# A change to a kernel

A Trainium2 kernel in Tile for eight cores. Each change is traced through the code before it is run; then its result is given, and at the end why.

## The reference

~~~python
import numpy as np
import jax
import jax.numpy as jnp
def _softmax(x, axis=-1):
    return jax.nn.softmax(x, axis=axis)
def _gelu(x):
    return jax.nn.gelu(x, approximate=True)
def _silu(x):
    return jax.nn.silu(x)
def _sigmoid(x):
    return jax.nn.sigmoid(x)
def _layernorm(x, axis=-1, eps=1e-05):
    m = jnp.mean(x, axis=axis, keepdims=True)
    v = jnp.var(x, axis=axis, keepdims=True)
    return (x - m) / jnp.sqrt(v + eps)
def _scatter_add(tgt, idx, src, axis=0):
    return tgt.at[idx].add(src)
def _segment_sum(src, seg, n):
    return jax.ops.segment_sum(src, seg, n)
kernel_name = 'mk_seq_preln_d1_jaxref_r8_7f64cf'
def setup_float32(seed: int=0):
    np.random.seed(seed)
    _w = jnp.asarray
    def _L0_attn_setup():
        import jax, jax.numpy as jnp
        import numpy as np
        B, S, D, H = (2, 256, 256, 16)
        HD = D // H
        def _alibi_slopes(num_heads):
            ratio = 2.0 ** (-8.0 / num_heads)
            return ratio ** jnp.arange(1, num_heads + 1, dtype=jnp.float32)
        key = jax.random.key(0)
        ks = jax.random.split(key, 9)
        sd = 1.0 / np.sqrt(D)
        inp = {'x': jax.random.normal(ks[0], (B, S, D), dtype=jnp.float32)}
        for i, name in enumerate(['Wq', 'Wk', 'Wv', 'Wo']):
            inp[name] = jax.random.normal(ks[1 + i], (D, D), dtype=jnp.float32) * sd
        for i, name in enumerate(['bq', 'bk', 'bv', 'bo']):
            inp[name] = jax.random.normal(ks[5 + i], (D,), dtype=jnp.float32) * 0.02
        return inp
    _L0_attn_in = _L0_attn_setup()
    def _L0_ffn_setup():
        import jax, jax.numpy as jnp
        import numpy as np
        EPS = 1e-08
        def _quantize(w):
            gamma = jnp.mean(jnp.abs(w))
            return jnp.clip(jnp.round(w / (gamma + EPS)), -1.0, 1.0)
        def _bitlinear(x, w):
            return jnp.matmul(x, _quantize(w).T)
        key = jax.random.key(0)
        k1, k2, k3, k4 = jax.random.split(key, 4)
        d, h = (256, 704)
        x = jax.random.normal(k1, (4, 256, d), dtype=jnp.float32)
        w1 = jax.random.normal(k2, (h, d), dtype=jnp.float32)
        w2 = jax.random.normal(k3, (h, d), dtype=jnp.float32)
        w3 = jax.random.normal(k4, (d, h), dtype=jnp.float32)
        return {'x': x, 'w1': w1, 'w2': w2, 'w3': w3}
    _L0_ffn_in = _L0_ffn_setup()
    _d = {'L0_attn_x': _L0_attn_in['x'], 'L0_attn_Wq': _L0_attn_in['Wq'], 'L0_attn_bq': _L0_attn_in['bq'], 'L0_attn_Wk': _L0_attn_in['Wk'], 'L0_attn_bk': _L0_attn_in['bk'], 'L0_attn_Wv': _L0_attn_in['Wv'], 'L0_attn_bv': _L0_attn_in['bv'], 'L0_attn_Wo': _L0_attn_in['Wo'], 'L0_attn_bo': _L0_attn_in['bo'], 'L0_ffn_w1': _L0_ffn_in['w1'], 'L0_ffn_w2': _L0_ffn_in['w2'], 'L0_ffn_w3': _L0_ffn_in['w3']}
    _x0 = _d['L0_attn_x']
    _d['L0_attn_x'] = jax.random.normal(jax.random.fold_in(jax.random.key(0), 1), (1, 2048, 256), dtype=_x0.dtype)
    del _x0
    return _d
def reference_float32(L0_attn_x, L0_attn_Wq, L0_attn_bq, L0_attn_Wk, L0_attn_bk, L0_attn_Wv, L0_attn_bv, L0_attn_Wo, L0_attn_bo, L0_ffn_w1, L0_ffn_w2, L0_ffn_w3):
    def _L0_attn_ref(x, Wq, bq, Wk, bk, Wv, bv, Wo, bo):
        import jax, jax.numpy as jnp
        import numpy as np
        B, S, D, H = (2, 256, 256, 16)
        HD = D // H
        def _alibi_slopes(num_heads):
            ratio = 2.0 ** (-8.0 / num_heads)
            return ratio ** jnp.arange(1, num_heads + 1, dtype=jnp.float32)
        b, s, d = x.shape
        def proj(W, bias):
            return (x @ W + bias).reshape(b, s, H, HD).transpose(0, 2, 1, 3)
        q, k, v = (proj(Wq, bq), proj(Wk, bk), proj(Wv, bv))
        scores = jnp.einsum('bhqd,bhkd->bhqk', q, k) / jnp.sqrt(jnp.float32(HD))
        distances = jnp.arange(1 - s, 1, dtype=jnp.float32)
        bias = _alibi_slopes(H)[None, :, None, None] * distances[None, None, None, :]
        scores = scores + bias
        causal = jnp.tril(jnp.ones((s, s), dtype=bool))[None, None]
        scores = jnp.where(causal, scores, jnp.finfo(scores.dtype).min)
        attn = jax.nn.softmax(scores, axis=-1)
        ctx = jnp.einsum('bhqk,bhkd->bhqd', attn, v)
        ctx = ctx.transpose(0, 2, 1, 3).reshape(b, s, d)
        return ctx @ Wo + bo
    def _L0_ffn_ref(x, w1, w2, w3):
        import jax, jax.numpy as jnp
        import numpy as np
        EPS = 1e-08
        def _quantize(w):
            gamma = jnp.mean(jnp.abs(w))
            return jnp.clip(jnp.round(w / (gamma + EPS)), -1.0, 1.0)
        def _bitlinear(x, w):
            return jnp.matmul(x, _quantize(w).T)
        x1 = _bitlinear(x, w1)
        x2 = _bitlinear(x, w2)
        hidden = jax.nn.sigmoid(x1) * x2
        return _bitlinear(hidden, w3)
    x = L0_attn_x
    x = x + _L0_attn_ref(_layernorm(x, axis=-1), L0_attn_Wq, L0_attn_bq, L0_attn_Wk, L0_attn_bk, L0_attn_Wv, L0_attn_bv, L0_attn_Wo, L0_attn_bo)
    x = x + _L0_ffn_ref(_layernorm(x, axis=-1), L0_ffn_w1, L0_ffn_w2, L0_ffn_w3)
    return x
_drawn_inputs = setup_float32
def setup_float32(seed=0):
    import zlib
    import numpy as np
    out = dict(_drawn_inputs(seed))
    spreads = {}
    factors = {'L0_attn_bq': 6.572, 'L0_attn_bk': 8.0}
    for name, (base, spread) in spreads.items():
        noise = np.random.default_rng([zlib.crc32(name.encode()), seed]).standard_normal(out[name].shape)
        drawn = base * np.exp(spread * noise) if base else spread * noise
        out[name] = jnp.asarray(drawn.astype(out[name].dtype))
    for name, factor in factors.items():
        out[name] = (out[name] * factor).astype(out[name].dtype)
    return out
def setup_inputs():
    return {k: jnp.asarray(v).astype(jnp.bfloat16) for k, v in setup_float32(0).items()}
def reference(**inputs):
    out = reference_float32(**{k: v.astype(jnp.float32) for k, v in inputs.items()})
    return jax.tree.map(lambda v: v.astype(jnp.bfloat16), out)
~~~

## The kernel

This version passes the check below.

~~~python
import contextlib
import numpy as np
import ml_dtypes
import concourse.bass as bass
from concourse import mybir
BF = mybir.dt.bfloat16
F32 = mybir.dt.float32
I32 = mybir.dt.int32
ALU = mybir.AluOpType
ACTF = mybir.ActivationFunctionType
AX = mybir.AxisListType
S, D, H, HD = 2048, 256, 16, 16
NCH, CH = 4, 512
FF = 704
GROUPS = [list(range(8))]
def input_shard_spec():
    return {}
def _split_bf16(v, n):
    out = []
    r = np.asarray(v, np.float64)
    for _ in range(n):
        a = r.astype(ml_dtypes.bfloat16)
        out.append(a)
        r = r - a.astype(np.float64)
    return out
def _tables():
    j = np.arange(S)
    ka = np.zeros((2, 2, 32, S), ml_dtypes.bfloat16)
    qa = np.zeros((8, 2, 2, 32, S), ml_dtypes.bfloat16)
    for e in (16, 17):
        ka[:, :, e] = 128 * (j // 128)
        ka[:, :, e + 2] = j % 128
    ka[:, :, 20:23] = 1.0
    for c in range(8):
        for h in range(2):
            s = np.float32(2.0 ** (-8.0 / H)) ** np.float32(2 * c + h + 1)
            shi, slo = _split_bf16(s, 2)
            su = float(shi) + float(slo)
            qa[c, :, h, 16] = qa[c, :, h, 18] = shi
            qa[c, :, h, 17] = qa[c, :, h, 19] = slo
            for k, part in enumerate(_split_bf16(-su * j, 3)):
                qa[c, :, h, 20 + k] = part
    ident = np.eye(128, dtype=np.float32)
    p = np.arange(128)
    tri = np.where(p[:, None] > p[None, :], -1e30, 0.0)
    cst = np.concatenate([ident, tri], 1).astype(ml_dtypes.bfloat16)
    return ka.reshape(128, S), qa.reshape(8, 128, S), cst
def kernel(tc, ins, outs):
    nc = tc.nc
    x = ins["L0_attn_x"][0]
    out = outs[0][0]
    ka_np, qa_np, cst_np = _tables()
    ka_d = nc.inline_tensor(ka_np, name="t_ka")
    qa_d = nc.inline_tensor(qa_np, name="t_qa")
    cst_d = nc.inline_tensor(cst_np, name="t_cst")
    pid = nc.partition_id()
    def own(ap):
        return ap[bass.ds(pid, 1)].squeeze(0)
    with contextlib.ExitStack() as st:
        con = st.enter_context(tc.tile_pool(name="con", bufs=1))
        wk = st.enter_context(tc.tile_pool(name="wk", bufs=2))
        pP = st.enter_context(tc.tile_pool(name="pP", bufs=5))
        psc = st.enter_context(tc.psum_pool(name="psc", bufs=3))
        pctx = st.enter_context(tc.psum_pool(name="pctx", bufs=1))
        pm = st.enter_context(tc.psum_pool(name="pm", bufs=1))
        def ct(shape, dt, name):
            return con.tile(shape, dt, name=name)
        xg = [ct([128, 2, 512], BF, f"xg{c}") for c in range(2)]
        xg2 = ct([128, 2, 2, 512], BF, "xg2")
        gsum = ct([1, 8, 4], F32, "gsum")
        w12g = ct([128, 8, 2, 2, 88], BF, "w12g")
        w3g = ct([128, 8, 6, 32], BF, "w3g")
        cA = ct([128, 2, 128], BF, "cA")
        cB = [ct([128, 2, 64], BF, f"cB{c}") for c in range(2)]
        oA = ct([128, 8, D], BF, "oA")
        oB = [ct([64, 8, D], BF, f"oB{c}") for c in range(2)]
        shared = [t[:] for t in [xg[1], xg2, gsum, w12g, w3g, cA, oA] + cB + oB]
        st.enter_context(tc.manual_schedule())
        cc = st.enter_context(tc.collective(replica_groups=GROUPS, sems=11, shared_outs=shared))
        sem = dict(zip(("x1", "x2", "ws", "w", "c0", "c1", "c2", "c3", "oA", "oB0", "oB1"), cc.sems))
        nc.scalar.preload_act_table_set("natural_log_exp_and_others")
        xo = [ct([128, D], BF, f"xo{a}") for a in range(2)]
        xown = own(x.rearrange("(c s p) d -> s c p d", s=8, p=64))
        xl = ct([128, 4, D], BF, "xl")
        nc.sync.dma_start(out=xl[:], in_=x[0:CH].rearrange("(t p) d -> p t d", p=128))
        nc.scalar.dma_start(out=xo[0][0:64], in_=xown[1])
        wst = ct([128, 3, 2, 32], BF, "wst")
        wsrc = [own(ins[n].rearrange("(k p) (s e) -> s p k e", p=128, s=8)) for n in ("L0_attn_Wq", "L0_attn_Wk", "L0_attn_Wv")]
        cst = ct([128, 256], BF, "cst")
        ident = cst[:, 0:128]
        tri = cst[:, 128:256]
        bst = ct([1, 2, 32], BF, "bst")
        ka = [ct([128, CH], BF, f"ka{c}") for c in range(NCH)]
        qa = [ct([128, CH], BF, f"qa{c}") for c in range(NCH)]
        qsrc = own(qa_d)
        def load_aug(c):
            nc.sync.dma_start(out=ka[c][:], in_=ka_d[:, c * CH:(c + 1) * CH])
            nc.sync.dma_start(out=qa[c][:], in_=qsrc[:, c * CH:(c + 1) * CH])
        w12s = ct([128, 2, D], BF, "w12s")
        w3s = ct([32, FF], BF, "w3s")
        for c2 in range(2):
            nc.sync.dma_start(out=xo[1][64 * c2:64 * c2 + 64], in_=xown[2 + c2])
        nc.scalar.dma_start(out=cst[:], in_=cst_d[:, :])
        nc.sync.dma_start(out=wst[:, 1], in_=wsrc[1])
        nc.sync.dma_start(out=wst[:, 0], in_=wsrc[0])
        for q, n in enumerate(("L0_attn_bq", "L0_attn_bk")):
            nc.sync.dma_start(out=bst[:, q], in_=own(ins[n].rearrange("(s o e) -> s o e", s=8, o=1)))
        load_aug(0)
        nc.sync.dma_start(out=wst[:, 2], in_=wsrc[2])
        for i, n in enumerate(("L0_ffn_w1", "L0_ffn_w2")):
            nc.sync.dma_start(out=w12s[0:88, i], in_=own(ins[n].rearrange("(s p) d -> s p d", s=8)))
        nc.sync.dma_start(out=w3s[:], in_=own(ins["L0_ffn_w3"].rearrange("(s p) f -> s p f", s=8)))
        load_aug(1)
        load_aug(2)
        nc.sync.dma_start(out=xo[0][64:128], in_=xown[0])
        wo = ct([128, 2, D], BF, "wo")
        for h in range(2):
            nc.sync.dma_start(out=wo[:, h], in_=ins["L0_attn_Wo"].rearrange("(r h e) d -> h r e d", r=8, h=2)[h])
        load_aug(3)
        bvt = ct([128, 2], BF, "bvt")
        for h in range(2):
            nc.sync.dma_start(out=bvt[:, h:h + 1], in_=ins["L0_attn_bv"].rearrange("(r h e o) -> h r e o", r=8, h=2, o=1)[h])
        bo = ct([1, D], BF, "bo")
        nc.sync.dma_start(out=bo[:], in_=ins["L0_attn_bo"].rearrange("(o d) -> o d", o=1))
        xB = ct([64, 2, D], BF, "xB")
        for c2 in range(2):
            nc.sync.dma_start(out=xB[:, c2], in_=xown[2 + c2])
        eps = ct([128, 1], F32, "eps")
        nc.gpsimd.memset(eps[:], 1e-5)
        wqk = ct([128, 2, 2, 2, 2, 32], BF, "wqk")
        nc.gpsimd.memset(wqk[:], 0.0)
        brow = ct([1, 2, 2, 2, 32], BF, "brow")
        nc.gpsimd.memset(brow[:], 0.0)
        vaug = [ct([128, 4, 2, 17], BF, f"vaug{c}") for c in range(NCH)]
        for c in range(NCH):
            nc.gpsimd.memset(vaug[c][:], 1.0)
        ones = ct([128, 128], BF, "ones")
        nc.gpsimd.memset(ones[:], 1.0)
        onesf = ct([128, 128], F32, "onesf")
        nc.gpsimd.memset(onesf[:], 1.0)
        wab = ct([128, 4], F32, "wab")
        nc.gpsimd.memset(wab[:], 0.0)
        QT = [ct([128, CH], BF, f"QT{c}") for c in range(NCH)]
        KT = [ct([128, CH], BF, f"KT{c}") for c in range(NCH)]
        bqk = ct([128, 2], F32, "bqk")
        xnTo = [ct([128, 2, 2, 64], BF, f"xnTo{a}") for a in range(2)]
        xnt = [ct([128, D], BF, f"xn{a}") for a in range(2)]
        stt = ct([128, 6, 6], F32, "stt")
        mv = ct([128, 6, 2], F32, "mv")
        rs = ct([128, 6, 2], F32, "rs")
        xnl = ct([128, 4, D], BF, "xnl")
        nmr = ct([128, 2], F32, "nmr")
        def stats(i, src):
            P = src.shape[0]
            nc.vector.bn_stats(out=stt[0:P, i], in_=src)
            nc.vector.bn_aggr(out=mv[0:P, i], in_=stt[0:P, i])
        def rstd(a, b):
            P = 64 if a == 4 else 128
            nc.scalar.activation(rs[0:P, a:b, 0], mv[0:P, a:b, 1], ACTF.Ln, bias=eps[0:P])
            nc.scalar.activation(rs[0:P, a:b, 1], rs[0:P, a:b, 0], ACTF.Exp, scale=-0.5)
        def apply(eng, i, src, dst):
            P = dst.shape[0]
            eng.tensor_scalar(out=dst, in0=src, scalar1=mv[0:P, i, 0:1], scalar2=rs[0:P, i, 1:2], op0=ALU.subtract, op1=ALU.mult)
        def ln_first():
            for t in range(4):
                stats(t, xl[:, t])
            rstd(0, 4)
            stats(4, xo[0][0:64])
            rstd(4, 5)
            apply(nc.vector, 0, xl[:, 0], xnl[:, 0])
            nc.vector.scalar_tensor_tensor(out=nmr[:], in0=mv[:, 2:4, 0], scalar=-1.0, in1=rs[:, 2:4, 1], op0=ALU.mult, op1=ALU.mult)
            apply(nc.vector, 1, xl[:, 1], xnl[:, 1])
            apply(nc.vector, 4, xo[0][0:64], xnt[0][0:64])
            for t in (2, 3):
                nc.scalar.activation(xnl[:, t], xl[:, t], ACTF.Identity, bias=nmr[:, t - 2:t - 1], scale=rs[:, t, 1:2])
            for q in (1, 0):
                for r in range(2):
                    nc.vector.tensor_scalar(out=wqk[:, q, :, r, :, 0:16], in0=wst[:, q].rearrange("p k (h e) -> p k h e", h=2), scalar1=0.25 if q == 0 else 1.0, scalar2=None, op0=ALU.mult)
                    nc.gpsimd.tensor_copy(out=brow[:, q, r, :, 0:16], in_=bst[:, q].rearrange("p (h e) -> p h e", h=2))
            stats(5, xo[1][:])
            rstd(5, 6)
            nc.scalar.preload_act_table_set("exp_and_others")
            tps = psc.tile([128, 2, 1024], BF, name="tpx", tag="sc")
            for t in range(4):
                for k in range(2):
                    nc.tensor.transpose(tps[:, k, t * 128:(t + 1) * 128], xnl[:, t, k * 128:(k + 1) * 128], ident)
                warm(1)
            for k in range(2):
                nc.vector.tensor_copy(out=xg[0][:, k], in_=tps[:, k, 0:512])
            bias_cols()
            warm(2)
            apply(nc.vector, 5, xo[1][:], xnt[1][:])
        def ln_send(a):
            P = (64, 128)[a]
            tp = pm.tile([128, 2, P], BF, name="tp", tag="m")
            for k in range(2):
                nc.tensor.transpose(tp[:, k], xnt[a][0:P, k * 128:(k + 1) * 128], ident[0:P, 0:P])
            if a == 0:
                nc.vector.tensor_copy(out=xnTo[0][:, 1], in_=tp[:])
                cc.remote_dma_broadcast_einops(xg[1][:], xnTo[0][:, 1], remote_sem=sem["x1"], repeat="R p k f -> S p k (R f)")
                cc.wait_inc(sem["x1"], 16, acquire=[xg[1][:]])
            else:
                nc.vector.tensor_copy(out=xnTo[1][:].rearrange("p c k r -> p k c r"), in_=tp[:].rearrange("p k (c r) -> p k c r", c=2))
                cc.remote_dma_broadcast_einops(xg2[:].rearrange("p c k r -> p (c k) r"), xnTo[1][:].rearrange("p c k r -> p (c k) r"), remote_sem=sem["x2"], repeat="R p k f -> S p k (R f)")
                cc.wait_inc(sem["x2"], 16, acquire=[xg2[:]])
        def xnT(c, k):
            return xg[c][:, k] if c < 2 else xg2[:, c - 2, k]
        def bias_cols():
            pb = pm.tile([128, 2], F32, name="pb", tag="m")
            for q in range(2):
                nc.tensor.matmul(pb[:, q:q + 1], lhsT=brow[:, q].rearrange("p a b c -> p (a b c)"), rhs=ones[0:1, 0:1], start=True, stop=True)
            nc.vector.tensor_scalar(out=bqk[:, 0:1], in0=pb[:, 0:1], scalar1=0.25, scalar2=None, op0=ALU.mult)
            nc.vector.tensor_copy(out=bqk[:, 1:2], in_=pb[:, 1:2])
        def proj_first():
            pk = psc.tile([128, 512], F32, name="pk", tag="sc")
            pq = psc.tile([128, 512], F32, name="pq", tag="sc")
            for t, aug in ((pk, ka[0]), (pq, qa[0])):
                nc.tensor.matmul(t[:], lhsT=ident, rhs=aug[:], start=True, stop=False)
            for k in range(2):
                for t, q in ((pk, 1), (pq, 0)):
                    nc.tensor.matmul(t[:], lhsT=wqk[:, q, k].rearrange("p a b c -> p (a b c)"), rhs=xnT(0, k), start=False, stop=(k == 1))
            for a, b in ((0, 128), (128, 512)):
                nc.scalar.activation(KT[0][:, a:b], pk[:, a:b], ACTF.Identity, bias=bqk[:, 1:2])
            nc.vector.tensor_scalar(out=QT[0][:], in0=pq[:], scalar1=bqk[:, 0:1], scalar2=None, op0=ALU.add)
        def proj(c, q):
            ps = pm.tile([128, 512], F32, name="psm", tag="m")
            for k in range(2):
                nc.tensor.matmul(ps[:], lhsT=wqk[:, q, k].rearrange("p a b c -> p (a b c)"), rhs=xnT(c, k), start=(k == 0), stop=(k == 1))
            dst, aug = (KT[c], ka[c]) if q else (QT[c], qa[c])
            nc.vector.scalar_tensor_tensor(out=dst[:], in0=ps[:], scalar=bqk[:, q:q + 1], in1=aug[:], op0=ALU.add, op1=ALU.add)
        def proj_v(c):
            pv = pm.tile([128, 4, 32], F32, name="pv", tag="m")
            for t in range(4):
                for k in range(2):
                    nc.tensor.matmul(pv[:, t], lhsT=xnT(c, k)[:, 128 * t:128 * t + 128], rhs=wst[:, 2, k], start=(k == 0), stop=(k == 1))
            nc.vector.tensor_copy(out=vaug[c][:, :, :, 0:16], in_=pv[:].rearrange("p t (h e) -> p t h e", h=2))
        wth = ct([128, 8], F32, "wth")
        I16 = mybir.dt.int16
        wa12 = ct([88, 2 * D], BF, "wa12")
        wa3 = ct([32, FF], BF, "wa3")
        def w_sum0():
            for d_, s_ in ((wa12[:], w12s[0:88].rearrange("p i d -> p (i d)")), (wa3[:], w3s[:])):
                nc.vector.tensor_scalar(out=d_.bitcast(I16), in0=s_.bitcast(I16), scalar1=0x7FFF, scalar2=None, op0=ALU.bitwise_and)
        def w_sum1():
            pa = pm.tile([128, 4], F32, name="pa", tag="m")
            for i in range(2):
                for k in range(2):
                    nc.tensor.matmul(pa[:, i:i + 1], lhsT=wa12[:, i * D + 128 * k:i * D + 128 * k + 128], rhs=ones[0:88, 0:1], start=(k == 0), stop=(k == 1), skip_group_check=True)
            for m in range(6):
                n = 128 if m < 5 else 64
                nc.tensor.matmul(pa[0:n, 2:3], lhsT=wa3[:, 128 * m:128 * m + n], rhs=ones[0:32, 0:1], start=(m == 0), stop=(m == 5), skip_group_check=True)
            nc.vector.tensor_copy(out=wab[:, 0:3], in_=pa[:, 0:3])
        def w_sum2():
            ps = pm.tile([1, 4], F32, name="ps1", tag="m")
            nc.tensor.matmul(ps[:], lhsT=onesf[:, 0:1], rhs=wab[:], start=True, stop=True)
            ws = ct([1, 4], F32, "ws")
            nc.vector.tensor_copy(out=ws[:], in_=ps[:])
            cc.remote_dma_broadcast_einops(gsum[:], ws[:], remote_sem=sem["ws"], repeat="R p f -> S p R f")
            cc.wait_inc(sem["ws"], 16, acquire=[gsum[:]])
        gsr = ct([1, 4], F32, "gsr")
        def w_thr0():
            nc.vector.tensor_reduce(out=gsr[:], in_=gsum[:].rearrange("p r f -> p f r"), axis=AX.X, op=ALU.add)
        def w_thr1():
            ps = pm.tile([128, 4], F32, name="ps2", tag="m")
            nc.tensor.matmul(ps[:], lhsT=onesf[0:1, :], rhs=gsr[:], start=True, stop=True)
            nc.vector.tensor_scalar(out=wth[:, 0:3], in0=ps[:, 0:3], scalar1=1.0 / (FF * D), scalar2=1e-8, op0=ALU.mult, op1=ALU.add)
            nc.vector.tensor_scalar(out=wth[:, 3:6], in0=wth[:, 0:3], scalar1=-0.5, scalar2=None, op0=ALU.mult)
            nc.vector.tensor_scalar(out=wth[:, 0:3], in0=wth[:, 0:3], scalar1=0.5, scalar2=None, op0=ALU.mult)
        w12q = ct([88, 2, D], BF, "w12q")
        w3q = ct([32, FF], BF, "w3q")
        w3r = ct([32, FF], BF, "w3r")
        tmp = ct([88, 2, D], BF, "wtmp")
        tmp3 = ct([32, FF], BF, "wtmp3")
        def w_quant(which):
            for i, (s_, t_, d_, P) in enumerate(((w12s[0:88, 0], tmp[:, 0], w12q[:, 0], 88), (w12s[0:88, 1], tmp[:, 1], w12q[:, 1], 88), (w3s[:], tmp3[:], w3r[:], 32))):
                if i not in which:
                    continue
                nc.vector.tensor_scalar(out=t_, in0=s_, scalar1=wth[0:P, 3 + i:4 + i], scalar2=None, op0=ALU.is_lt)
                nc.vector.scalar_tensor_tensor(out=d_, in0=s_, scalar=wth[0:P, i:i + 1], in1=t_, op0=ALU.is_gt, op1=ALU.subtract)
            if 2 in which:
                for a, b, m in ((0, 80, 5), (80, 88, 1)):
                    dv = w3q[:, 8 * a:8 * b].rearrange("p (m r e) -> p r m e", m=m, r=8)
                    nc.gpsimd.tensor_copy(out=dv, in_=w3r[:].rearrange("p (r h) -> p r h", r=8)[:, :, a:b].rearrange("p r (m e) -> p r m e", m=m))
        w12o = ct([128, 2, 2, 88], BF, "w12o")
        w3o = ct([128, 6, 32], BF, "w3o")
        def w_tr():
            tp = pm.tile([128, 2, 2, 88], BF, name="tpw", tag="m")
            for k in range(2):
                for i in range(2):
                    nc.tensor.transpose(tp[:, k, i], w12q[:, i, k * 128:(k + 1) * 128], ident[0:88, 0:88])
            nc.vector.tensor_copy(out=w12o[:], in_=tp[:])
        def w_tr3():
            tp = pm.tile([128, 6, 32], BF, name="tpv", tag="m")
            for m in range(6):
                n = 16 if m < 5 else 8
                nc.tensor.transpose(tp[0:8 * n, m], w3q[:, 128 * m:128 * m + 8 * n], ident[0:32, 0:32])
            nc.vector.tensor_copy(out=w3o[:, 0:5], in_=tp[:, 0:5])
            nc.vector.tensor_copy(out=w3o[0:64, 5], in_=tp[0:64, 5])
            cc.remote_dma_broadcast_einops(w12g[:].rearrange("p s k i h -> p s (k i h)"), w12o[:].rearrange("p k i h -> p (k i h)"), remote_sem=sem["w"], repeat="R p f -> S p R f")
            cc.remote_dma_broadcast_einops(w3g[:].rearrange("p s m d -> p s (m d)"), w3o[:].rearrange("p m d -> p (m d)"), remote_sem=sem["w"], repeat="R p f -> S p R f")
            cc.wait_inc(sem["w"], 32, acquire=[w12g[:], w3g[:]])
        w12T = ct([128, 2, 2, FF], BF, "w12T")
        def w_local():
            for k in range(2):
                for i in range(2):
                    nc.gpsimd.tensor_copy(out=w12T[:, k, i, 0:640].rearrange("p (m r e) -> p r m e", m=5, r=8), in_=w12g[:, :, k, i, 0:80].rearrange("p r (m e) -> p r m e", m=5))
                    nc.gpsimd.tensor_copy(out=w12T[:, k, i, 640:704].rearrange("p (r e) -> p r e", r=8), in_=w12g[:, :, k, i, 80:88])
        nc.gpsimd.memset(w3o[64:128, 5], 0.0)
        xbA = ct([128, D], F32, "xbA")
        xbB = ct([64, 2, D], F32, "xbB")
        def resid():
            bvb = ct([128, 2, 128], BF, "bvb")
            for h in range(2):
                nc.vector.tensor_scalar(out=bvb[:, h], in0=ones[:], scalar1=bvt[:, h:h + 1], scalar2=None, op0=ALU.mult)
            pb = pm.tile([128, D], F32, name="pbb", tag="m")
            nc.tensor.matmul(pb[:], lhsT=bvb[:, 0], rhs=wo[:, 0], start=True, stop=False)
            nc.tensor.matmul(pb[:], lhsT=bvb[:, 1], rhs=wo[:, 1], start=False, stop=False)
            nc.tensor.matmul(pb[:], lhsT=ones[0:1, :], rhs=bo[:], start=False, stop=True)
            nc.vector.tensor_tensor(out=xbA[:], in0=xo[0][:], in1=pb[:], op=ALU.add)
            for c in range(2):
                nc.vector.tensor_tensor(out=xbB[:, c], in0=xB[:, c], in1=pb[0:64], op=ALU.add)
        glist = []
        for c in range(NCH):
            banks = []
            for kb in range(4 * c):
                for h in range(2):
                    banks.append([(h, kb, 0)])
            for h in range(2):
                banks.append([(h, 4 * c, 0)])
            for h in range(2):
                banks.append([(h, 4 * c + 1, 128), (h, 4 * c + 3, 384)])
            for h in range(2):
                banks.append([(h, 4 * c + 2, 256)])
            gs = [banks[i:i + 2] for i in range(0, len(banks), 2)]
            for i, g in enumerate(gs):
                glist.append((c, g, i == 0, i == len(gs) - 1))
        G = len(glist)
        sct, ptt, cxt = {}, {}, {}
        def scores(gis):
            for gi in gis:
                c, g, _, _ = glist[gi]
                sc = sct[gi] = psc.tile([128, 2, 512], F32, name="sc", tag="sc")
                for b, pieces in enumerate(g):
                    off = 0
                    for (h, kb, q0) in pieces:
                        if kb >= 4 * c:
                            nc.tensor.matmul(sc[:, b, off:off + 128], lhsT=ident, rhs=tri, start=off == 0, stop=False, skip_group_check=True)
                        off += 512 - q0
            for gi in gis:
                c, g, _, _ = glist[gi]
                sc = sct[gi]
                for b, pieces in enumerate(g):
                    off = 0
                    for (h, kb, q0) in pieces:
                        n = 512 - q0
                        rg = (kb % 2) * 2 + h
                        pr = slice(32 * rg, 32 * rg + 32)
                        nc.tensor.matmul(sc[:, b, off:off + n], lhsT=KT[kb // 4][pr, (kb % 4) * 128:(kb % 4 + 1) * 128], rhs=QT[c][pr, q0:512], start=kb < 4 * c, stop=True, skip_group_check=True, tile_position=(32 * rg, 0))
                        off += n
        def expo(gi):
            g = glist[gi][1]
            w = sum(512 - q0 for (_, _, q0) in g[0])
            pt = ptt[gi] = pP.tile([128, 2, 512], BF, name="pt")
            nc.scalar.activation(pt[:, :, 0:w], sct[gi][:, :, 0:w], ACTF.Exp)
        def av(gi):
            c, g, first, last = glist[gi]
            if first:
                cxt[c] = pctx.tile([128, 4, 2, 32], F32, name="cx")
            cx = cxt[c]
            for b, pieces in enumerate(g):
                off = 0
                for (h, kb, q0) in pieces:
                    for t in range(q0 // 128, 4):
                        nc.tensor.matmul(cx[:, t, h, 0:17], lhsT=ptt[gi][:, b, off:off + 128], rhs=vaug[kb // 4][:, kb % 4, h], start=first, stop=last, skip_group_check=True)
                        first = False
                        off += 128
            if last:
                normalise(c)
        cT = [ct([32, 512], BF, f"cT{c}") for c in range(NCH)]
        def normalise(c):
            cx = cxt[c]
            rz = wk.tile([128, 4, 2, 1], F32, name="rz")
            cn = wk.tile([128, 4, 2, 16], BF, name="cn")
            if c < NCH - 1:
                cs = wk.tile([128, 4, 2, 17], F32, name="cs")
                nc.vector.tensor_copy(out=cs[:], in_=cx[:, :, :, 0:17])
            else:
                cs = cx
            nc.vector.reciprocal(out=rz[:], in_=cs[:, :, :, 16:17])
            nc.vector.tensor_tensor(out=cn[:], in0=cs[:, :, :, 0:16], in1=rz[:].broadcast_to([128, 4, 2, 16]), op=ALU.mult)
            def rest():
                tp = pm.tile([32, 512], BF, name="tpc", tag="m")
                for t in range(4):
                    nc.tensor.transpose(tp[:, t * 128:(t + 1) * 128], cn[:, t].rearrange("p h e -> p (h e)"), ident)
                nc.vector.tensor_copy(out=cT[c][:], in_=tp[:])
                dst = cA[:, :, 64 * (1 - c):64 * (2 - c)] if c < 2 else cB[c - 2][:]
                for h in range(2):
                    cc.remote_dma_broadcast_einops(dst[:, h], cT[c][16 * h:16 * h + 16], remote_sem=sem[f"c{c}"], rearrange="R p (S f) -> S (R p) f")
                cc.wait_inc(sem[f"c{c}"], 32, acquire=[dst])
            pending.append(rest)
        pending = []
        def ffn_steps(P, cl, xb, oall, osem, stores, tail):
            S_ = {}
            nm = osem
            def s_wo():
                po = pm.tile([P, D], F32, name="po", tag="m")
                for h in range(2):
                    nc.tensor.matmul(po[:], lhsT=cl[:, h], rhs=wo[:, h], start=(h == 0), stop=(h == 1))
                y = S_["y"] = ct([P, D], F32, "y" + nm)
                nc.vector.tensor_tensor(out=y[:], in0=po[:], in1=xb, op=ALU.add)
                stt = ct([P, 6], F32, "st" + nm)
                mv = ct([P, 2], F32, "mv" + nm)
                sm = ct([P, 4], F32, "sm" + nm)
                nc.vector.bn_stats(out=stt[:], in_=y[:])
                nc.vector.bn_aggr(out=mv[:], in_=stt[:])
                r = sm[:, 1:2]
                if tail:
                    nc.scalar.activation(sm[:, 0:1], mv[:, 1:2], ACTF.Ln, bias=eps[0:P])
                    nc.scalar.activation(r, sm[:, 0:1], ACTF.Exp, scale=-0.5)
                    nc.scalar.preload_act_table_set("exp_and_others")
                else:
                    nc.vector.tensor_scalar(out=sm[:, 0:1], in0=mv[:, 1:2], scalar1=1e-5, scalar2=None, op0=ALU.add)
                    ri = r.bitcast(I32)
                    nc.vector.tensor_scalar(out=sm[:, 2:3], in0=sm[:, 0:1], scalar1=-0.5, scalar2=None, op0=ALU.mult)
                    nc.vector.tensor_scalar(out=ri, in0=sm[:, 0:1].bitcast(I32), scalar1=1, scalar2=None, op0=ALU.logical_shift_right)
                    nc.vector.tensor_scalar(out=ri, in0=ri, scalar1=-1.0, scalar2=float(0x5F3759DF), op0=ALU.mult, op1=ALU.add)
                    for _ in range(2):
                        nc.vector.tensor_scalar(out=sm[:, 3:4], in0=r, scalar1=r, scalar2=sm[:, 2:3], op0=ALU.mult, op1=ALU.mult)
                        nc.vector.tensor_scalar(out=r, in0=sm[:, 3:4], scalar1=1.5, scalar2=r, op0=ALU.add, op1=ALU.mult)
                xn2 = S_["xn2"] = ct([P, D], BF, "xn2" + nm)
                nc.vector.tensor_scalar(out=xn2[:], in0=y[:], scalar1=mv[:, 0:1], scalar2=r, op0=ALU.subtract, op1=ALU.mult)
            def s_tr():
                tp = pm.tile([128, 2, P], BF, name="tp2", tag="m")
                for k in range(2):
                    nc.tensor.transpose(tp[:, k], S_["xn2"][:, k * 128:(k + 1) * 128], ident[0:P, 0:P])
                x2T = S_["x2T"] = ct([128, 2, P], BF, "x2T" + nm)
                nc.vector.tensor_copy(out=x2T[:], in_=tp[:])
                S_["th"] = ct([128, 6, P], F32, "th" + nm)
                S_["hd"] = ct([128, 6, P], BF, "hd" + nm)
            def mm1(i, ms):
                f = pm.tile([128, len(ms), P], F32, name="f", tag="m") if not (tail and i == 1) else pctx.tile([128, len(ms), P], F32, name="f2", tag="cx")
                for j, m in enumerate(ms):
                    n = 16 if m < 5 else 8
                    for k in range(2):
                        nc.tensor.matmul(f[0:8 * n, j], lhsT=w12T[:, k, i, 128 * m:128 * m + 8 * n], rhs=S_["x2T"][:, k], start=(k == 0), stop=(k == 1))
                return f
            def parts(ms):
                full = [m for m in ms if m < 5]
                r = [(128, slice(full[0], full[-1] + 1), slice(0, len(full)))]
                if 5 in ms:
                    r.append((64, slice(5, 6), slice(len(full), len(full) + 1)))
                return r
            def s_f1(ms):
                f = mm1(0, ms)
                for (pp, a, b) in parts(ms):
                    nc.scalar.activation(S_["th"][0:pp, a], f[0:pp, b], ACTF.Tanh, scale=0.5)
            def s_f2(ms):
                f = mm1(1, ms)
                for (pp, a, b) in parts(ms):
                    nc.vector.scalar_tensor_tensor(out=S_["hd"][0:pp, a], in0=S_["th"][0:pp, a], scalar=1.0, in1=f[0:pp, b], op0=ALU.add, op1=ALU.mult)
            def s_o():
                p2 = pm.tile([P, D], F32, name="p2", tag="m")
                for m in range(6):
                    pp = 128 if m < 5 else 64
                    nc.tensor.matmul(p2[:], lhsT=S_["hd"][0:pp, m], rhs=w3g[0:pp, :, m], start=(m == 0), stop=(m == 5))
                ob = ct([P, D], BF, "ob" + nm)
                nc.vector.scalar_tensor_tensor(out=ob[:], in0=p2[:], scalar=0.5, in1=S_["y"][:], op0=ALU.mult, op1=ALU.add)
                cc.remote_dma_broadcast_einops(oall[:], ob[:], remote_sem=sem[osem], repeat="R p f -> S p R f")
                cc.wait_inc(sem[osem], 16, acquire=[oall[:]])
                for c, a in stores:
                    nc.sync.dma_start(out=out[c * CH:(c + 1) * CH, :].rearrange("(r p) d -> p r d", r=8), in_=oall[a:a + 64])
            if P == 128:
                mid = [lambda ms=ms, f=f: f(ms) for ms in ((0, 1, 2), (3, 4, 5)) for f in (s_f1, s_f2)]
            else:
                mid = [lambda: s_f1(range(6)), lambda: s_f2(range(6))]
            return [s_wo, s_tr] + mid + [s_o]
        fA = ffn_steps(128, cA, xbA[:], oA, "oA", ((1, 0), (0, 64)), False)
        fB = ffn_steps(64, cB[0], xbB[:, 0], oB[0], "oB0", ((2, 0),), False)
        fC = ffn_steps(64, cB[1], xbB[:, 1], oB[1], "oB1", ((3, 0),), True)
        def flush():
            while pending:
                pending.pop(0)()
        zz = ct([128, 512], BF, "zz")
        nc.vector.memset(zz[:], 0.0)
        def warm(n):
            w = pctx.tile([128, 512], F32, name="warm", tag="cx")
            for i in range(n):
                nc.tensor.matmul(w[:], lhsT=zz[:, 0:128], rhs=zz[:], start=True, stop=True)
        warm(14)
        ln_first()
        P = lambda c, q: (lambda: proj(c, q))
        V = lambda c: (lambda: proj_v(c))
        proj_first()
        ln_send(0)
        proj_v(0)
        w_sum0()
        fill = {
            0: [P(1, 1)],
            1: [P(1, 0)],
            2: [w_sum1],
            3: [V(1)],
            4: [lambda: ln_send(1), w_sum2],
            6: [flush],
            7: [P(2, 1)],
            8: [w_thr0, w_thr1],
            9: [P(2, 0), lambda: w_quant((2,))],
            10: [V(2)],
            11: [lambda: w_quant((0, 1))],
            12: [w_tr],
            13: [flush],
            14: [w_tr3],
            15: [P(3, 1)],
            16: [resid],
            17: [P(3, 0)],
            18: [w_local, V(3)],
            19: [fA[0]],
            22: [fA[1]],
            23: [fA[2]],
            25: [flush, fA[3]],
            26: [fA[4]],
            28: [fA[5]],
            29: [fA[6]],
            30: [fB[0]],
            33: [fB[1]],
            34: [fB[2]],
        }
        for g in range(G):
            if g % 2 == 0:
                scores([i for i in (g, g + 1) if i < G])
            expo(g)
            if g >= 2:
                av(g - 2)
            for f in fill.get(g, ()):
                f()
        nc.scalar.preload_act_table_set("natural_log_exp_and_others")
        for g in range(G - 2, G):
            av(g)
        fB[3]()
        flush()
        fB[4]()
        for f in fC:
            f()
~~~

## The check

Each version is built for the chip and then run in the instruction-level simulator with its race detector on. The run must end, and the outputs must be finite and agree with the reference within bounds. A version can fail by a data race, a semaphore race, a deadlock, NaN or inf, wrong values, a read of memory that it has not written, or a refusal by the build. The simulator fills memory that was never written with NaN and refuses most reads of bytes that still belong to an earlier tile. Tile gives a tile its slot at its first write; tiles of one tag take their slots in the order in which the code first writes them, while other ready work may be reordered; a deadlock over slots is found when the kernel is built.

## Change 1, to the kernel above

~~~diff
--- before.py
+++ after.py
@@ -25,33 +25,29 @@
     return out
 def _tables():
     j = np.arange(S)
-    ka = np.zeros((2, 2, 32, S), ml_dtypes.bfloat16)
-    qa = np.zeros((8, 2, 2, 32, S), ml_dtypes.bfloat16)
+    aug = np.zeros((8, 2, 2, 32, S), ml_dtypes.bfloat16)
     for e in (16, 17):
-        ka[:, :, e] = 128 * (j // 128)
-        ka[:, :, e + 2] = j % 128
-    ka[:, :, 20:23] = 1.0
+        aug[:, 0, :, e] = 128 * (j // 128)
+        aug[:, 0, :, e + 2] = j % 128
+    aug[:, 0, :, 20:23] = 1.0
     for c in range(8):
         for h in range(2):
             s = np.float32(2.0 ** (-8.0 / H)) ** np.float32(2 * c + h + 1)
             shi, slo = _split_bf16(s, 2)
             su = float(shi) + float(slo)
-            qa[c, :, h, 16] = qa[c, :, h, 18] = shi
-            qa[c, :, h, 17] = qa[c, :, h, 19] = slo
+            aug[c, 1, h, 16] = aug[c, 1, h, 18] = shi
+            aug[c, 1, h, 17] = aug[c, 1, h, 19] = slo
             for k, part in enumerate(_split_bf16(-su * j, 3)):
-                qa[c, :, h, 20 + k] = part
-    ident = np.eye(128, dtype=np.float32)
+                aug[c, 1, h, 20 + k] = part
     p = np.arange(128)
     tri = np.where(p[:, None] > p[None, :], -1e30, 0.0)
-    cst = np.concatenate([ident, tri], 1).astype(ml_dtypes.bfloat16)
-    return ka.reshape(128, S), qa.reshape(8, 128, S), cst
+    return aug.reshape(8, 128, S), np.concatenate([np.eye(128), tri], 1).astype(ml_dtypes.bfloat16)
 def kernel(tc, ins, outs):
     nc = tc.nc
     x = ins["L0_attn_x"][0]
     out = outs[0][0]
-    ka_np, qa_np, cst_np = _tables()
-    ka_d = nc.inline_tensor(ka_np, name="t_ka")
-    qa_d = nc.inline_tensor(qa_np, name="t_qa")
+    aug_np, cst_np = _tables()
+    aug_d = nc.inline_tensor(aug_np, name="t_aug")
     cst_d = nc.inline_tensor(cst_np, name="t_cst")
     pid = nc.partition_id()
     def own(ap):
@@ -90,12 +86,10 @@
         ident = cst[:, 0:128]
         tri = cst[:, 128:256]
         bst = ct([1, 2, 32], BF, "bst")
-        ka = [ct([128, CH], BF, f"ka{c}") for c in range(NCH)]
-        qa = [ct([128, CH], BF, f"qa{c}") for c in range(NCH)]
-        qsrc = own(qa_d)
+        aug = [ct([128, CH], BF, f"aug{c}") for c in range(NCH)]
+        asrc = own(aug_d)
         def load_aug(c):
-            nc.sync.dma_start(out=ka[c][:], in_=ka_d[:, c * CH:(c + 1) * CH])
-            nc.sync.dma_start(out=qa[c][:], in_=qsrc[:, c * CH:(c + 1) * CH])
+            nc.sync.dma_start(out=aug[c][:], in_=asrc[:, c * CH:(c + 1) * CH])
         w12s = ct([128, 2, D], BF, "w12s")
         w3s = ct([32, FF], BF, "w3s")
         for c2 in range(2):
@@ -127,9 +121,9 @@
             nc.sync.dma_start(out=xB[:, c2], in_=xown[2 + c2])
         eps = ct([128, 1], F32, "eps")
         nc.gpsimd.memset(eps[:], 1e-5)
-        wqk = ct([128, 2, 2, 2, 2, 32], BF, "wqk")
-        nc.gpsimd.memset(wqk[:], 0.0)
-        brow = ct([1, 2, 2, 2, 32], BF, "brow")
+        wkq = ct([128, 2, 2, 2, 32], BF, "wkq")
+        nc.gpsimd.memset(wkq[:], 0.0)
+        brow = ct([1, 2, 2, 32], BF, "brow")
         nc.gpsimd.memset(brow[:], 0.0)
         vaug = [ct([128, 4, 2, 17], BF, f"vaug{c}") for c in range(NCH)]
         for c in range(NCH):
@@ -140,9 +134,10 @@
         nc.gpsimd.memset(onesf[:], 1.0)
         wab = ct([128, 4], F32, "wab")
         nc.gpsimd.memset(wab[:], 0.0)
-        QT = [ct([128, CH], BF, f"QT{c}") for c in range(NCH)]
-        KT = [ct([128, CH], BF, f"KT{c}") for c in range(NCH)]
-        bqk = ct([128, 2], F32, "bqk")
+        KQ = [ct([128, CH], BF, f"KQ{c}") for c in range(NCH)]
+        KR = [ct([128, CH], BF, f"KR{c}") for c in range(NCH)]
+        QR = [ct([128, CH], BF, f"QR{c}") for c in range(NCH)]
+        bcol = ct([128, 1], F32, "bcol")
         xnTo = [ct([128, 2, 2, 64], BF, f"xnTo{a}") for a in range(2)]
         xnt = [ct([128, D], BF, f"xn{a}") for a in range(2)]
         stt = ct([128, 6, 6], F32, "stt")
@@ -173,10 +168,9 @@
             apply(nc.vector, 4, xo[0][0:64], xnt[0][0:64])
             for t in (2, 3):
                 nc.scalar.activation(xnl[:, t], xl[:, t], ACTF.Identity, bias=nmr[:, t - 2:t - 1], scale=rs[:, t, 1:2])
-            for q in (1, 0):
-                for r in range(2):
-                    nc.vector.tensor_scalar(out=wqk[:, q, :, r, :, 0:16], in0=wst[:, q].rearrange("p k (h e) -> p k h e", h=2), scalar1=0.25 if q == 0 else 1.0, scalar2=None, op0=ALU.mult)
-                    nc.gpsimd.tensor_copy(out=brow[:, q, r, :, 0:16], in_=bst[:, q].rearrange("p (h e) -> p h e", h=2))
+            for i, q, f in ((0, 1, 1.0), (1, 0, 0.25)):
+                nc.vector.tensor_scalar(out=wkq[:, :, i, :, 0:16], in0=wst[:, q].rearrange("p k (h e) -> p k h e", h=2), scalar1=f, scalar2=None, op0=ALU.mult)
+                nc.gpsimd.tensor_scalar(out=brow[:, i, :, 0:16], in0=bst[:, q].rearrange("p (h e) -> p h e", h=2), scalar1=f, scalar2=None, op0=ALU.mult)
             stats(5, xo[1][:])
             rstd(5, 6)
             nc.scalar.preload_act_table_set("exp_and_others")
@@ -206,28 +200,30 @@
         def xnT(c, k):
             return xg[c][:, k] if c < 2 else xg2[:, c - 2, k]
         def bias_cols():
-            pb = pm.tile([128, 2], F32, name="pb", tag="m")
-            for q in range(2):
-                nc.tensor.matmul(pb[:, q:q + 1], lhsT=brow[:, q].rearrange("p a b c -> p (a b c)"), rhs=ones[0:1, 0:1], start=True, stop=True)
-            nc.vector.tensor_scalar(out=bqk[:, 0:1], in0=pb[:, 0:1], scalar1=0.25, scalar2=None, op0=ALU.mult)
-            nc.vector.tensor_copy(out=bqk[:, 1:2], in_=pb[:, 1:2])
+            pb = pm.tile([128, 1], F32, name="pb", tag="m")
+            nc.tensor.matmul(pb[:], lhsT=brow[:].rearrange("p a b c -> p (a b c)"), rhs=ones[0:1, 0:1], start=True, stop=True)
+            nc.vector.tensor_copy(out=bcol[:], in_=pb[:])
         def proj_first():
             pk = psc.tile([128, 512], F32, name="pk", tag="sc")
-            pq = psc.tile([128, 512], F32, name="pq", tag="sc")
-            for t, aug in ((pk, ka[0]), (pq, qa[0])):
-                nc.tensor.matmul(t[:], lhsT=ident, rhs=aug[:], start=True, stop=False)
+            nc.tensor.matmul(pk[:], lhsT=ident, rhs=aug[0][:], start=True, stop=False)
             for k in range(2):
-                for t, q in ((pk, 1), (pq, 0)):
-                    nc.tensor.matmul(t[:], lhsT=wqk[:, q, k].rearrange("p a b c -> p (a b c)"), rhs=xnT(0, k), start=False, stop=(k == 1))
+                nc.tensor.matmul(pk[:], lhsT=wkq[:, k].rearrange("p a b c -> p (a b c)"), rhs=xnT(0, k), start=False, stop=(k == 1))
             for a, b in ((0, 128), (128, 512)):
-                nc.scalar.activation(KT[0][:, a:b], pk[:, a:b], ACTF.Identity, bias=bqk[:, 1:2])
-            nc.vector.tensor_scalar(out=QT[0][:], in0=pq[:], scalar1=bqk[:, 0:1], scalar2=None, op0=ALU.add)
-        def proj(c, q):
+                nc.scalar.activation(KQ[0][0:64, a:b], pk[0:64, a:b], ACTF.Identity, bias=bcol[0:64])
+            nc.vector.tensor_scalar(out=QR[0][0:64], in0=pk[64:128], scalar1=bcol[64:128], scalar2=None, op0=ALU.add)
+            nc.sync.dma_start(out=KR[0][64:128], in_=KQ[0][0:64])
+        def proj(c):
             ps = pm.tile([128, 512], F32, name="psm", tag="m")
             for k in range(2):
-                nc.tensor.matmul(ps[:], lhsT=wqk[:, q, k].rearrange("p a b c -> p (a b c)"), rhs=xnT(c, k), start=(k == 0), stop=(k == 1))
-            dst, aug = (KT[c], ka[c]) if q else (QT[c], qa[c])
-            nc.vector.scalar_tensor_tensor(out=dst[:], in0=ps[:], scalar=bqk[:, q:q + 1], in1=aug[:], op0=ALU.add, op1=ALU.add)
+                nc.tensor.matmul(ps[:], lhsT=wkq[:, k].rearrange("p a b c -> p (a b c)"), rhs=xnT(c, k), start=(k == 0), stop=(k == 1))
+            if c == 1:
+                for dst, r in ((QR[1], slice(64, 128)), (KQ[1], slice(0, 64))):
+                    nc.vector.scalar_tensor_tensor(out=dst[0:64], in0=ps[r], scalar=bcol[r], in1=aug[1][r], op0=ALU.add, op1=ALU.add)
+            else:
+                nc.vector.scalar_tensor_tensor(out=KQ[c][:], in0=ps[:], scalar=bcol[:], in1=aug[c][:], op0=ALU.add, op1=ALU.add)
+                for r in (0, 64):
+                    nc.sync.dma_start(out=QR[c][r:r + 64], in_=KQ[c][64:128])
+            nc.sync.dma_start(out=KR[c][64:128], in_=KQ[c][0:64])
         def proj_v(c):
             pv = pm.tile([128, 4, 32], F32, name="pv", tag="m")
             for t in range(4):
@@ -321,16 +317,10 @@
                 nc.vector.tensor_tensor(out=xbB[:, c], in0=xB[:, c], in1=pb[0:64], op=ALU.add)
         glist = []
         for c in range(NCH):
-            banks = []
-            for kb in range(4 * c):
-                for h in range(2):
-                    banks.append([(h, kb, 0)])
-            for h in range(2):
-                banks.append([(h, 4 * c, 0)])
-            for h in range(2):
-                banks.append([(h, 4 * c + 1, 128), (h, 4 * c + 3, 384)])
-            for h in range(2):
-                banks.append([(h, 4 * c + 2, 256)])
+            banks = [[(h, kb, 0)] for kb in range(4 * c) for h in range(2)]
+            banks += [[(h, 4 * c, 0)] for h in range(2)]
+            banks += [[(h, 4 * c + 1, 128), (h, 4 * c + 3, 384)] for h in range(2)]
+            banks += [[(h, 4 * c + 2, 256)] for h in range(2)]
             gs = [banks[i:i + 2] for i in range(0, len(banks), 2)]
             for i, g in enumerate(gs):
                 glist.append((c, g, i == 0, i == len(gs) - 1))
@@ -353,12 +343,14 @@
                     off = 0
                     for (h, kb, q0) in pieces:
                         n = 512 - q0
-                        rg = (kb % 2) * 2 + h
+                        rep = kb % 2 if c > 1 else 0
+                        kt = (KQ, KR)[rep][kb // 4]
+                        rg = rep * 2 + h
                         pr = slice(32 * rg, 32 * rg + 32)
-                        nc.tensor.matmul(sc[:, b, off:off + n], lhsT=KT[kb // 4][pr, (kb % 4) * 128:(kb % 4 + 1) * 128], rhs=QT[c][pr, q0:512], start=kb < 4 * c, stop=True, skip_group_check=True, tile_position=(32 * rg, 0))
+                        nc.tensor.matmul(sc[:, b, off:off + n], lhsT=kt[pr, (kb % 4) * 128:(kb % 4 + 1) * 128], rhs=QR[c][pr, q0:512], start=kb < 4 * c, stop=True, skip_group_check=True, tile_position=(32 * rg, 0))
                         off += n
         def expo(gi):
-            g = glist[gi][1]
+            c, g, _, _ = glist[gi]
             w = sum(512 - q0 for (_, _, q0) in g[0])
             pt = ptt[gi] = pP.tile([128, 2, 512], BF, name="pt")
             nc.scalar.activation(pt[:, :, 0:w], sct[gi][:, :, 0:w], ACTF.Exp)
@@ -488,41 +480,41 @@
                 nc.tensor.matmul(w[:], lhsT=zz[:, 0:128], rhs=zz[:], start=True, stop=True)
         warm(14)
         ln_first()
-        P = lambda c, q: (lambda: proj(c, q))
+        P = lambda c: (lambda: proj(c))
         V = lambda c: (lambda: proj_v(c))
         proj_first()
         ln_send(0)
         proj_v(0)
         w_sum0()
         fill = {
-            0: [P(1, 1)],
-            1: [P(1, 0)],
-            2: [w_sum1],
-            3: [V(1)],
-            4: [lambda: ln_send(1), w_sum2],
+            0: [P(1)],
+            2: [lambda: ln_send(1)],
+            3: [w_sum1],
+            4: [V(1)],
+            5: [w_sum2],
             6: [flush],
-            7: [P(2, 1)],
+            7: [P(2)],
             8: [w_thr0, w_thr1],
-            9: [P(2, 0), lambda: w_quant((2,))],
-            10: [V(2)],
-            11: [lambda: w_quant((0, 1))],
-            12: [w_tr],
-            13: [flush],
-            14: [w_tr3],
-            15: [P(3, 1)],
-            16: [resid],
-            17: [P(3, 0)],
-            18: [w_local, V(3)],
-            19: [fA[0]],
-            22: [fA[1]],
-            23: [fA[2]],
-            25: [flush, fA[3]],
-            26: [fA[4]],
-            28: [fA[5]],
-            29: [fA[6]],
-            30: [fB[0]],
-            33: [fB[1]],
-            34: [fB[2]],
+            9: [V(2), lambda: w_quant((2,))],
+            10: [lambda: w_quant((0, 1))],
+            11: [w_tr],
+            12: [flush],
+            13: [w_tr3],
+            14: [resid],
+            15: [P(3)],
+            16: [V(3)],
+            17: [fA[0], w_local],
+            20: [fA[1]],
+            21: [fA[2]],
+            23: [fA[3]],
+            24: [flush],
+            25: [fA[4]],
+            27: [fA[5]],
+            28: [fA[6]],
+            29: [fB[0]],
+            32: [fB[1]],
+            33: [fB[2]],
+            35: [fB[3]],
         }
         for g in range(G):
             if g % 2 == 0:
@@ -535,7 +527,6 @@
         nc.scalar.preload_act_table_set("natural_log_exp_and_others")
         for g in range(G - 2, G):
             av(g)
-        fB[3]()
         flush()
         fB[4]()
         for f in fC:
~~~

### Trace

1. The diff, hunk by hunk.
   - `_tables`: `ka` and `qa` become one `aug` of shape (8, 2, 2, 32, S), with index 0 of the second axis for keys and index 1 for queries. It is reshaped to (8, 128, S).
   - Loads: `aug[c]` replaces `ka[c]` and `qa[c]`, read through `asrc = own(aug_d)`.
   - Weights: `wkq` [128,2,2,2,32] replaces `wqk`, and `brow` shrinks to [1,2,2,32].
   - SBUF: `KQ`, `KR`, `QR` (four each) and `bcol` replace `KT`, `QT`, `bqk`.
   - `ln_first`: two vector scalings, and `nc.gpsimd.tensor_scalar` in place of the gpsimd copies.
   - `bias_cols`, `proj_first`, `proj`: one matmul group for both K and Q, then new SBUF-to-SBUF DMAs on `nc.sync`. The `pq` tile (tag `sc`) is gone.
   - `glist`: rewritten comprehensions. `scores`: `rep`, `kt`, `rg`. `expo`: unpacks `c`.
   - `fill`: steps moved, and `fB[3]` goes to 35.

2. Table layout. Reshaping (2,2,32) puts K h0 at partitions 0-31, K h1 at 32-63, Q h0 at 64-95 and Q h1 at 96-127. Rows 16/17 hold `128*(j//128)` against shi/slo, rows 18/19 hold `j%128` against shi/slo, and rows 20-22 hold 1.0 against the three parts of -su·j. The pairs are the earlier ones. The largest K entry is 1920 = 15·128, exact in bf16. Values agree.

3. Weights. `wkq[:, :, i, :, 0:16]` is [128,2,2,16], and so is the rearranged `wst[:, q]`. The loop `((0, 1, 1.0), (1, 0, 0.25))` sends K to i=0 and Q to i=1. `wkq[:, k]` flattened gives 128 columns ordered (i,h,32), matching the table. The zero memset covers e = 16..31, so rows 16-31 of the product are 0.

4. Bias. `brow` is scaled on gpsimd, SBUF to SBUF, one partition, no PSUM operand. The factor 0.25 is a power of two, so bf16 loses nothing against the old scaling after the matmul. `pb` is [128,1] and `bcol` takes all 128 rows. The `brow` memset comes first on the same tile. Closed.

5. `proj_first`. `pk` accumulates the identity times `aug[0]` (start=True), then two products with `start=False`, the second stopping: one open group in its bank. ACT reads `pk[0:64]` with `bias=bcol[0:64]` into `KQ[0][0:64]`. VectorE reads `pk[64:128]` with `scalar1=bcol[64:128]` and writes `QR[0][0:64]`. Do ACT and VectorE collide in the bank? They use quadrants 0-1 and 2-3, and the Trainium skill's PSUM page measures different quadrants of one bank as clean.

6. Is the 64-to-0 partition shift legal? The operand spans start at 64 and 0 with 64 rows each. The Trainium skill's VectorE page describes outputs and inputs starting in different quadrants as merely holding the instruction; its refusal NCC_IBIR297 compares SBUF inputs with each other. `QR[0]` has one SBUF input, the scalar. In `proj(1)`, `scalar_tensor_tensor` has `ps[r]` in PSUM, `bcol[r]` and `aug[1][r]`, all at the same start (64, then 0). There are never two SBUF tensor inputs, so the hang condition does not arise, and only one tensor input is in PSUM. Closed.

7. Which halves are written, and which read?
   - c=0: `KQ[0][0:64]`, `QR[0][0:64]`, `KR[0][64:128]`.
   - c=1: `KQ[1][0:64]`, `QR[1][0:64]`, `KR[1][64:128]`.
   - c=2,3: all of `KQ[c]`, both halves of `QR[c]` from `KQ[c][64:128]`, and `KR[c][64:128]`.

   In `scores`, c<2 gives rep 0, rg = h, `pr` within 0:64 of `KQ` and `QR[c]`: written. For c=2, kb=5: rep 1, `KR[1]`, rg 2/3, rows 64-127 of `KR[1]` and `QR[2]`: written. For c=3, kb=14: rep 0, `KQ[3][0:64]` and `QR[3][0:64]`: written. The unwritten halves (`QR[0]`, `QR[1]`, `KQ[0]`, `KQ[1]` above 64; `KR` below 64) are never addressed. `KQ[2][64:128]` holds queries but rep 0 stops at row 63.

8. DMA order. The KR and QR copies read `KQ`, and matmuls read the copies. Issue order on the sync queue settles nothing, but every operand is a Tile tile, so Tile generates the waits. `KQ`, `KR`, `QR` are written once per byte. All input loads stand ahead of `KR[0]` in the sync program, and the output stores come later, from fill 28, so no load is stuck behind a copy whose producer needs it.

9. Row tiles. Two row tiles of one tiling mode that write one bank and quadrant, with no wait or explicit drain between them, would collide. A group holds two banks, one per h. The paired pieces `4c+1` and `4c+3` are both odd, so for c>1 both take rep 1; for c≤1 both take rep 0. Each bank sees one row tile after the full-array `tri` matmul, whose start clears the bits before `start=False` pieces. The tile position equals the operands' start partition 32·rg on both `kt` and `QR`.

10. `glist`. The comprehension keeps the kb-then-h order. Group counts are 3, 7, 11, 15: chunks start at g = 0, 3, 10, 21 and G = 36.

11. Schedule deadlines for projections. Group 3's scores come at g=2, and `P(1)` is in fill 0; `xg[1]` was acquired in `ln_send(0)`. Chunk 2 scores at g=10: `P(2)` at 7, `xg2` acquired at 2. Group 21 is scored at g=20: `P(3)` at 15. Values: `V(1)` at 4, kb=4 first used by `av(7)` at g=9; `V(2)` at 9, first used by `av(18)`; `V(3)` at 16.

12. Flushes. `normalise(0)` runs in av(2) at g=4, flush at 6. `normalise(1)` in av(9) at g=11, flush at 12. `normalise(2)` in av(20) at g=22, flush at 24. Then `fA[0]` at 17 has `cA` and `xbA` (`resid` at 14); `fB[0]` at 29 has `cB[0]`. Each send has its own semaphore and keeps its wait count (16 or 32), and every core runs the same order, each send before its wait. No cross-core cycle appears.

13. Weight path. `w_sum1` at 3, `w_sum2` at 5, thresholds at 8, quantisation at 9 and 10, `w_tr` at 11, `w_tr3` at 13 (sends and acquires `w`), `w_local` at 17, first `w12T` reader `fA[2]` at 21. Each producer precedes its reader. `fB[3]` at 35 follows `fB[2]` at 33, ahead of `fB[4]`.

14. PSUM slots. `psc` is 3×2 banks, plus one each for `pctx` and `pm`: 8. Tag `sc` is now tpx, pk, sc0, sc1, ...; at g=2, sc2 reuses pk's slot and sc3 sc0's, released by `expo(0)`. For even g the pair needs exps g-3 and g-2, both already in the program. Every `pm` tile is evacuated inside its own step, so a single slot cannot cycle.

15. Space and names. SBUF loses four 1 KiB tiles per partition to `aug` and gains four with `KR`, while `wkq` halves: no growth. No use of `ka`, `qa`, `KT`, `QT`, `wqk`, `bqk` remains in the printed lines.

16. Weighing: no fault was found. The riskiest new access is the half-written `KQ`/`KR`/`QR`, closed by `rep = kb % 2 if c > 1 else 0` together with `rg = rep * 2 + h`. The remaining doubt is a builder check on the partition-shifting vector writes, which step 6 found no rule against. The forecast is a pass.

Verdict before the run: it passes the check (chance of passing: 87 in 100).

### Result

The version passed the check.

## Why change 1 passed

A near version produced NaN or inf:

~~~text
concourse.bass_interp.WorkerFailure: Worker process crashed during simulation: 1 (exit code 1)
Worker 1 raised bass_rust.NonfiniteError: dt.float32@sc_337_set:[[1024, 128], [1, 1024]]_acted has 3 nonfinite elements, 0.002288818359375%
~~~

From that version to this one (the hunks that bear on the fault; 2 others are left out):

~~~diff
--- before.py
+++ after.py
@@ -40,5 +40,7 @@
             for k, part in enumerate(_split_bf16(-su * j, 3)):
                 aug[c, 1, h, 20 + k] = part
-    return aug.reshape(8, 128, S), np.eye(128, dtype=np.float32).astype(ml_dtypes.bfloat16)
+    p = np.arange(128)
+    tri = np.where(p[:, None] > p[None, :], -1e30, 0.0)
+    return aug.reshape(8, 128, S), np.concatenate([np.eye(128), tri], 1).astype(ml_dtypes.bfloat16)
 def kernel(tc, ins, outs):
     nc = tc.nc
@@ -331,4 +334,13 @@
                     off = 0
                     for (h, kb, q0) in pieces:
+                        if kb >= 4 * c:
+                            nc.tensor.matmul(sc[:, b, off:off + 128], lhsT=ident, rhs=tri, start=off == 0, stop=False, skip_group_check=True)
+                        off += 512 - q0
+            for gi in gis:
+                c, g, _, _ = glist[gi]
+                sc = sct[gi]
+                for b, pieces in enumerate(g):
+                    off = 0
+                    for (h, kb, q0) in pieces:
                         n = 512 - q0
                         rep = kb % 2 if c > 1 else 0
@@ -336,7 +348,6 @@
                         rg = rep * 2 + h
                         pr = slice(32 * rg, 32 * rg + 32)
-                        nc.tensor.matmul(sc[:, b, off:off + n], lhsT=kt[pr, (kb % 4) * 128:(kb % 4 + 1) * 128], rhs=QR[c][pr, q0:512], start=off == 0, stop=True, skip_group_check=True, tile_position=(32 * rg, 0))
+                        nc.tensor.matmul(sc[:, b, off:off + n], lhsT=kt[pr, (kb % 4) * 128:(kb % 4 + 1) * 128], rhs=QR[c][pr, q0:512], start=kb < 4 * c, stop=True, skip_group_check=True, tile_position=(32 * rg, 0))
                         off += n
-        zero = nc.gpsimd.to_reg(0.0)
         def expo(gi):
             c, g, _, _ = glist[gi]
@@ -344,10 +355,4 @@
             pt = ptt[gi] = pP.tile([128, 2, 512], BF, name="pt")
             nc.scalar.activation(pt[:, :, 0:w], sct[gi][:, :, 0:w], ACTF.Exp)
-            off = 0
-            for (_, kb, q0) in g[0]:
-                if kb >= 4 * c:
-                    v = pt[:, :, off:off + 128]
-                    nc.gpsimd.affine_select(out=v, in_=v, pattern=[[0, 2], [1, 128]], compare_op=ALU.is_ge, fill=zero, base=0, channel_multiplier=-1)
-                off += 512 - q0
         def av(gi):
             c, g, first, last = glist[gi]
~~~

The easiest thing to lose here is the mask ahead of the exponential. Diagonal blocks get `lhsT=ident, rhs=tri` with `start=off == 0`, and the rewritten score matmul keeps `start=kb < 4 * c`. On diagonal pieces that is False, so by the Trainium skill's `has_written` rule it adds the score to `tri` in the first 128 columns of the piece and overwrites past them, where the bits are still clear. Future keys therefore reach `ACTF.Exp` near -1e30 and come out 0.

The near version has no such matmul: it exponentiated raw scores and only afterwards zeroed the future keys' entries with `affine_select`. The tables add slope times (key minus query). The steepest slope is 2^-0.5, about 0.707, and within one diagonal block the distance reaches 127, giving about 89.8 before q·k. fp32 exp overflows near 88.7. The message reports 3 nonfinite elements in the activated `sc` set, a 128 by 1024 write, and 3/131072 is its 0.00229 percent. So few elements fit a corner of a diagonal block, not an unwritten half tile.

That the steepest head is the culprit is likely; the message names neither head nor block. The deciding rule is code arithmetic plus the simulator's nonfinite message. What the later select would leave on a chip: not run.

The trace in hindsight. Step 7, matching written halves to read halves, and step 9, on row tiles and `start`, carried the pass. Step 9 noted that the `tri` start "clears the bits before `start=False` pieces", but no step asked whether unmasked scores could overflow in `Exp`. Step 12 is false: "Each send has its own semaphore". The `w12g` and `w3g` broadcasts share `sem["w"]`, and the two `h` sends of a chunk share `sem[f"c{c}"]`; each such pair is waited for with 32. Step 6 misreads the rule it cites: the held model there compares an instruction's starting quadrants with those of earlier instructions, and its inputs with its pointer scalar, but never its input with its own output. Its conclusion stands on the rest, since these writes have no two SBUF tensor inputs and their SBUF inputs start together. The pass settles, for the build and the simulator, step 16's doubt about vector writes that shift partitions; for the chip it settles nothing.

To carry over. When causal masking with a position bias is moved or rewritten, compute the largest unmasked score in a diagonal block (here slope times 127, plus q·k) and check that the mask reaches it before the exponential.
